# Shorter start-up and a rescheduled transit order in a hand-synchronised two-layer AdaLN kernel (modulation, first RMS sums, gate columns, scan and x-transpose slots)

A Trainium2 kernel in raw Bass, reviewed for correctness before it was run.

## The reference

~~~python
import numpy as np
import jax
import jax.numpy as jnp
def _softmax(x, axis=-1):
    return jax.nn.softmax(x, axis=axis)
def _gelu(x):
    return jax.nn.gelu(x, approximate=True)
def _silu(x):
    return jax.nn.silu(x)
def _sigmoid(x):
    return jax.nn.sigmoid(x)
def _layernorm(x, axis=-1, eps=1e-05):
    m = jnp.mean(x, axis=axis, keepdims=True)
    v = jnp.var(x, axis=axis, keepdims=True)
    return (x - m) / jnp.sqrt(v + eps)
def _scatter_add(tgt, idx, src, axis=0):
    return tgt.at[idx].add(src)
def _segment_sum(src, seg, n):
    return jax.ops.segment_sum(src, seg, n)
kernel_name = 'mk_adaln_d1_jaxref_r8_0d29f3'
def setup_inputs(seed: int=0):
    np.random.seed(seed)
    _w = jnp.asarray
    def _L0_attn_setup():
        import jax, jax.numpy as jnp
        import numpy as np
        EPS = 1.1920929e-07
        def _rms(x):
            return x * jax.lax.rsqrt(jnp.mean(x * x, axis=-1, keepdims=True) + EPS)
        key = jax.random.key(seed)
        k0, k1, k2, k3 = jax.random.split(key, 4)
        B, S, D, DFF = (4, 256, 256, 1024)
        x = jax.random.normal(k0, (B, S, D), dtype=jnp.float32)
        w_qkv = jax.random.normal(k1, (3 * D, D), dtype=jnp.float32) * 0.02
        w_swiglu = jax.random.normal(k2, (2 * DFF, D), dtype=jnp.float32) * 0.02
        w_out = jax.random.normal(k3, (D, DFF), dtype=jnp.float32) * 0.02
        return {'x': x, 'w_qkv': w_qkv, 'w_swiglu': w_swiglu, 'w_out': w_out}
    _L0_attn_in = _L0_attn_setup()
    def _L0_ffn_setup():
        import jax, jax.numpy as jnp
        import numpy as np
        DIM_IN = 256
        DIM_HIDDEN = 1024
        key = jax.random.key(seed)
        k_x, k_g, k_u, k_d = jax.random.split(key, 4)
        s_in = 1.0 / np.sqrt(DIM_IN)
        s_hid = 1.0 / np.sqrt(DIM_HIDDEN)
        x = jax.random.normal(k_x, (4, 256, DIM_IN), dtype=jnp.float32)
        w_gate = jax.random.uniform(k_g, (DIM_HIDDEN, DIM_IN), jnp.float32, -s_in, s_in)
        w_up = jax.random.uniform(k_u, (DIM_HIDDEN, DIM_IN), jnp.float32, -s_in, s_in)
        w_down = jax.random.uniform(k_d, (DIM_IN, DIM_HIDDEN), jnp.float32, -s_hid, s_hid)
        return {'x': x, 'w_gate': w_gate, 'w_up': w_up, 'w_down': w_down}
    _L0_ffn_in = _L0_ffn_setup()
    _L0_c = _w((lambda *s: np.random.randn(*s).astype(np.float32) * 0.05)(1, 256))
    _L0_wmod = _w((lambda *s: np.random.randn(*s).astype(np.float32) * 0.05)(256, 6 * 256) * 256 ** (-0.5))
    _d = {'L0_attn_x': _L0_attn_in['x'], 'L0_attn_w_qkv': _L0_attn_in['w_qkv'], 'L0_attn_w_swiglu': _L0_attn_in['w_swiglu'], 'L0_attn_w_out': _L0_attn_in['w_out'], 'L0_ffn_w_gate': _L0_ffn_in['w_gate'], 'L0_ffn_w_up': _L0_ffn_in['w_up'], 'L0_ffn_w_down': _L0_ffn_in['w_down'], 'L0_c': _L0_c, 'L0_wmod': _L0_wmod}
    _x0 = _d['L0_attn_x']
    _d['L0_attn_x'] = jax.random.normal(jax.random.fold_in(jax.random.key(seed), 1), (1, 2048, 256), dtype=_x0.dtype)
    del _x0
    return _d
def reference(L0_attn_x, L0_attn_w_qkv, L0_attn_w_swiglu, L0_attn_w_out, L0_ffn_w_gate, L0_ffn_w_up, L0_ffn_w_down, L0_c, L0_wmod):
    def _L0_attn_ref(x, w_qkv, w_swiglu, w_out):
        import jax, jax.numpy as jnp
        import numpy as np
        EPS = 1.1920929e-07
        def _rms(x):
            return x * jax.lax.rsqrt(jnp.mean(x * x, axis=-1, keepdims=True) + EPS)
        qkv = _rms(x) @ w_qkv.T
        q, k, v = jnp.split(qkv, 3, axis=-1)
        q = _rms(q)
        k = _rms(k)
        w = jnp.exp(k)
        kv_cum = jnp.cumsum(w * v, axis=1)
        w_cum = jnp.cumsum(w, axis=1)
        y = jax.nn.sigmoid(q) * (kv_cum / (w_cum + 1e-06))
        uv = y @ w_swiglu.T
        u, g = jnp.split(uv, 2, axis=-1)
        return x + u * jax.nn.silu(g) @ w_out.T
    def _L0_ffn_ref(x, w_gate, w_up, w_down):
        import jax, jax.numpy as jnp
        import numpy as np
        DIM_IN = 256
        DIM_HIDDEN = 1024
        gate = jnp.einsum('bsd,hd->bsh', x, w_gate)
        up = jnp.einsum('bsd,hd->bsh', x, w_up)
        gated = jax.nn.silu(gate) * up
        return jnp.einsum('bsh,dh->bsd', gated, w_down)
    x = L0_attn_x
    mod = (_silu(L0_c) @ L0_wmod).reshape(L0_c.shape[0], 6, 1, -1)
    sa, ca, ga, sb, cb, gb = (mod[:, 0], mod[:, 1], mod[:, 2], mod[:, 3], mod[:, 4], mod[:, 5])
    ga = (2 * (ga >= 0) - 1) * jnp.maximum(jnp.abs(ga), 0.25)
    gb = (2 * (gb >= 0) - 1) * jnp.maximum(jnp.abs(gb), 0.25)
    h = _layernorm(x, axis=-1) * (1 + ca) + sa
    x = x + ga * _L0_attn_ref(h, L0_attn_w_qkv, L0_attn_w_swiglu, L0_attn_w_out)
    h = _layernorm(x, axis=-1) * (1 + cb) + sb
    x = x + gb * _L0_ffn_ref(h, L0_ffn_w_gate, L0_ffn_w_up, L0_ffn_w_down)
    return x
_drawn_inputs = setup_inputs
def setup_inputs(seed=0):
    import zlib
    import numpy as np
    out = dict(_drawn_inputs(seed))
    spreads = {}
    factors = {'L0_attn_w_qkv': 8.0,
     'L0_attn_w_swiglu': 8.0,
     'L0_attn_w_out': 8.0,
     'L0_ffn_w_gate': 8.0,
     'L0_ffn_w_up': 8.0,
     'L0_ffn_w_down': 8.0}
    for name, (base, spread) in spreads.items():
        noise = np.random.default_rng([zlib.crc32(name.encode()), seed]).standard_normal(out[name].shape)
        drawn = base * np.exp(spread * noise) if base else spread * noise
        out[name] = jnp.asarray(drawn.astype(out[name].dtype))
    for name, factor in factors.items():
        out[name] = (out[name] * factor).astype(out[name].dtype)
    return out
~~~

## The kernel before

This version passed the check below.

Parts that the change does not touch are left out, as marked.

~~~python
import concourse.bass as bass
from concourse import mybir
from contextlib import ExitStack
P = 128
S, D, F = 2048, 256, 1024
CH = 512
NC = S // CH
TT = CH // P
KD = D // P
J = F // P
LN_EPS = 1e-05
RMS_EPS = 1.1920929e-07
CUM_EPS = 1e-06
GATE_MIN = 0.25
MIX, FFN = 0, 1
BLOCKS = [(MIX, 0)]
for _c in range(NC - 1):
    BLOCKS += [(MIX, _c + 1), (FFN, _c)]
BLOCKS.append((FFN, NC - 1))
NB = len(BLOCKS)
LN_EXP, SILU = "natural_log_exp_and_others", "silu_and_others"
LAG = 2
HS_SLOTS = LAG + 1
PROJECT_IN = {1: 2, 3: 3}
SCAN_IN = {0: 1, 2: 2, 4: 3}
SCAN_AT = {0: 2, 2: 1, 4: 1}
TRANSIT = [(w, 0) for w in "hkqvs"] + [(w, 1) for w in "hkqvs"]
for _b in range(1, NB + 1):
    _mix = BLOCKS[_b - 1][0] == MIX
    if _b in PROJECT_IN:
        TRANSIT += [("back", _b - 1)] + [(w, PROJECT_IN[_b]) for w in "hkq"]
        TRANSIT += [("x", BLOCKS[_b - 1][1])] * _mix + [("v", PROJECT_IN[_b])]
    else:
        TRANSIT += [("s", SCAN_IN.get(_b))] * (_b in SCAN_IN) + [("back", _b - 1)]
        TRANSIT += [("x", BLOCKS[_b - 1][1])] * _mix
PARTS = "kqv"
def turn(what, which):
    return TRANSIT.index((what, which))
def adaln_kernel(nc, x_d, c_d, wmod_d, wqkv_d, wmix_up_d, wmix_out_d, wffn_up_d, wffn_down_d, out_d):
    f32, f32r = mybir.dt.float32, mybir.dt.float32r
    ACT, ALU = mybir.ActivationFunctionType, mybir.AluOpType
    ctx = ExitStack()
    with ctx:
        at = [(nc.sbuf_base + 63) // 64 * 64]
        names = {}
        def place(name, shape, dt, offset=None):
            size = 4
            for n in shape[1:]:
# ... lines 49 to 85 left out
        ones_r = place("ones_r", [P, P], f32r)
        ones = place("ones", [P, P], f32, offset=names["x2_hi"])
        silu_c = place("silu_c", [P, KD], f32)
        silu_c_wide = place("silu_c_wide", [P, KD, P], f32, offset=names["x2_lo"])
        c_sb = place("c_sb", [P, KD], f32)
        cols = place("cols", [P, 6, KD], f32)
        col_t = place("col_t", [P, 2, KD], f32)
        stats = place("stats", [P, TT, 6], f32)
        mean_var = place("mean_var", [P, TT, 2], f32)
        rstd = place("rstd", [P, TT], f32)
        stats2 = place("stats2", [P, TT, 6], f32)
        mean_var2 = place("mean_var2", [P, TT, 2], f32)
        rstd2 = place("rstd2", [P, TT], f32)
# ... lines 99 to 104 left out
        def pb(name):
            return ctx.enter_context(nc.psum_tensor(name, [P, CH], f32))
# ... lines 107 to 113 left out
        def sem(name):
            return ctx.enter_context(nc.semaphore(name))
        c_in, wqkv_in = sem("c_in"), sem("wqkv_in")
        wmod_in = [sem(f"wmod_in{n}") for n in range(2)]
        tok_in = [sem(f"tok_in{n}") for n in range(NC)]
        up_in, down_in = ([sem(f"{n}_in{layer}") for layer in (MIX, FFN)] for n in ("up", "down"))
        consts, ident_ok, ones_ok = sem("consts"), sem("ident_ok"), sem("ones_ok")
        silu_c_ok, wide_ok = sem("silu_c_ok"), sem("wide_ok")
        mod_ps_ok, mod_ok, cols_ok = sem("mod_ps_ok"), sem("mod_ok"), sem("cols_ok")
        dve_step, pool_step, act_step = sem("dve_step"), sem("pool_step"), sem("act_step")
        wqkv_hi_ok, wqkv_lo_ok = sem("wqkv_hi_ok"), sem("wqkv_lo_ok")
        w_hi_ok = [sem(f"w_hi_ok{layer}") for layer in (MIX, FFN)]
        w_lo_ok = [[sem(f"w_lo_ok{layer}_{j}") for j in range(J)] for layer in (MIX, FFN)]
        stats_ok, rstd_ok, norm_ok = sem("stats_ok"), sem("rstd_ok"), sem("norm_ok")
        h_ok, h_sum_ok, h_rms_ok, hs_ok = sem("h_ok"), sem("h_sum_ok"), sem("h_rms_ok"), sem("hs_ok")
# ... lines 129 to 139 left out
        x2_fm_ok, x2_hi_ok, x2_lo_ok = sem("x2_fm_ok"), sem("x2_hi_ok"), sem("x2_lo_ok")
        final_ok, stored = sem("final_ok"), sem("stored")
        def sums_of_squares(engine, wait_ge, link, c):
            for n, (what, sq) in enumerate((("k", k_squares(c)), ("q", sq_q))):
                for f in range(KD):
                    wait_ge(tr_free[f], turn(what, c) + 1)
                if c >= 1:
                    wait_ge(tr_full[n], turn("s", c - 1) + 1)
                link(engine.tensor_tensor(sq[:, 0, :], sq[:, 0, :], sq[:, 1, :], ALU.add))
                link(engine.tensor_scalar(ss_hi[:, n, :], sq[:, 0, :], 1.0, 0.0, ALU.mult, ALU.add))
                engine.tensor_tensor(ss_lo[:, n, :], sq[:, 0, :], ss_hi[:, n, :].bitcast(f32), ALU.subtract).then_inc(ss_ok, 1)
        def split_lo(engine, wait_ge, layer, j):
            wait_ge(w_hi_ok[layer], 2 * j + 2)
# ... lines 153 to 158 left out
                wait_ge(y_hi_ok, KD * c + f + 1)
                engine.tensor_tensor(y_lo[:, f, :], v_fm[:, f, :], y_hi[:, f, :].bitcast(f32), ALU.subtract).then_inc(y_lo_ok, 1)
        block = ctx.enter_context(nc.Block())
        @block.sync
        def _(sp):
            sp.dma_start(c_sb[:, :], c_d).then_inc(c_in, 16)
            sp.dma_start(wmod[:, :, 0:2 * D], wmod_d[:, :, 0:2 * D]).then_inc(wmod_in[0], 16)
            tok_v = x_d.rearrange("a (c t p) d -> p (a c) t d", p=P, t=TT)
            sp.dma_start(tok[:, 0], tok_v[:, 0]).then_inc(tok_in[0], 16)
            sp.dma_start(wqkv_raw[:, :, :, :], wqkv_d).then_inc(wqkv_in, 16)
            sp.dma_start(wmod[:, :, 2 * D:6 * D], wmod_d[:, :, 2 * D:6 * D]).then_inc(wmod_in[1], 16)
            sp.dma_start(tok[:, 1], tok_v[:, 1]).then_inc(tok_in[1], 16)
            half = J // 2
            for n in range(2):
                sp.dma_start(up_raw[MIX][:, n * half:(n + 1) * half], wmix_up_d[:, n * half:(n + 1) * half]).then_inc(up_in[MIX], 16)
            sp.dma_start(down_raw[MIX][:, :, :], wmix_out_d).then_inc(down_in[MIX], 16)
            for n in range(2):
                sp.dma_start(up_raw[FFN][:, n * half:(n + 1) * half], wffn_up_d[:, n * half:(n + 1) * half]).then_inc(up_in[FFN], 16)
            sp.dma_start(down_raw[FFN][:, :, :], wffn_down_d).then_inc(down_in[FFN], 16)
            for c in range(2, NC):
                sp.dma_start(tok[:, c], tok_v[:, c]).then_inc(tok_in[c], 16)
            out_v = out_d.rearrange("a (c t p) d -> p (a c) t d", p=P, t=TT)
            for c in range(NC):
                for f in range(2):
                    sp.wait_ge(tr_free[f], turn("back", BLOCKS.index((FFN, c))) + 1)
                    sp.dma_start(out_v[:, c, 2 * f:2 * f + 2], tok[:, c, 2 * f:2 * f + 2]).then_inc(stored, 16)
            sp.wait_ge(stored, 16 * 2 * NC)
        @block.tensor
        def _(pe):
            def modulation():
                pe.wait_ge(wide_ok, KD)
                pe.wait_ge(wmod_in[0], 16)
                for k in range(KD):
                    last = nc.tensor.matmul(gate_ps[0][:, :], silu_c_wide[:, k, :], wmod[:, k, 0:2 * D], start=k == 0, stop=k == KD - 1)
                last.then_inc(mod_ps_ok, 1)
            def modulation_gate():
                pe.wait_ge(wmod_in[1], 16)
                for k in range(KD):
                    last = nc.tensor.matmul(gate_ps[1][:, 0:D], silu_c_wide[:, k, :], wmod[:, k, 2 * D:3 * D], start=k == 0, stop=k == KD - 1)
                last.then_inc(mod_ps_ok, 1)
            def modulation_columns():
                for m in range(2, 6):
                    for f in range(KD):
                        for k in range(KD):
                            col = m * D + f * P
                            last = nc.tensor.matmul(up_ps[0][:, m * KD + f:m * KD + f + 1], wmod[:, k, col:col + P],
                                                    silu_c[:, k:k + 1], start=k == 0, stop=k == KD - 1)
                last.then_inc(mod_ps_ok, 1)
            def transit_transpose(what, which, src):
                n = turn(what, which)
                for f in range(KD):
                    if n >= 1:
                        pe.wait_ge(tr_free[f], n)
                    for t in range(TT):
                        last = nc.tensor.transpose(tr_ps[f][:, t * P:(t + 1) * P], src[:, t, f * P:(f + 1) * P], ident[:, :])
                    last.then_inc(tr_full[f], 1)
            def transit_h(c):
                pe.wait_ge(hs_ok, c + 1)
                transit_transpose("h", c, hs_tok)
            def transit_x(c):
                pe.wait_ge(x2_ok, c + 1)
                transit_transpose("x", c, x2_tok)
            def transit_back(b):
                n = turn("back", b)
                pe.wait_ge(out_taken, KD * (b + 1))
                for g in range(2):
                    pe.wait_ge(tr_free[g], n)
                    for u in range(2):
                        for f in range(KD):
                            col = (u * KD + f) * P
                            tt = 2 * g + u
                            last = nc.tensor.transpose(tr_ps[g][:, col:col + P], out_fm[:, f, tt * P:(tt + 1) * P], ident[:, :])
                    last.then_inc(tr_full[g], 1)
            def project(what, c):
                part = PARTS.index(what)
                n = turn(what, c)
                if what == "k":
                    for f in range(KD):
                        pe.wait_ge(tr_free[f], turn("h", c) + 1)
                if c == 0:
                    pe.wait_ge(wqkv_lo_ok, part + 1)
                for f in range(KD):
                    pe.wait_ge(tr_free[f], n)
                    cols_f = slice(f * P, (f + 1) * P)
                    for k in range(KD):
                        nc.tensor.matmul(tr_ps[f][:, :], wqkv_hi[:, part, k, cols_f], h_hi[:, k, :], start=k == 0, stop=False)
                        nc.tensor.matmul(tr_ps[f][:, :], wqkv_hi[:, part, k, cols_f], h_lo[:, k, :], start=False, stop=False)
                        last = nc.tensor.matmul(tr_ps[f][:, :], wqkv_lo[:, part, k, cols_f], h_hi[:, k, :], start=False, stop=k == KD - 1)
                    last.then_inc(tr_full[f], 1)
            def sums(c):
                n = turn("s", c)
                for f in range(2):
                    pe.wait_ge(ss_ok, 2 * c + f + 1)
                    pe.wait_ge(tr_free[f], n)
                    nc.tensor.matmul(tr_ps[f][:, :], ones_r[:, :], ss_hi[:, f, :], start=True, stop=False)
                    nc.tensor.matmul(tr_ps[f][:, :], ones_r[:, :], ss_lo[:, f, :], start=False, stop=True).then_inc(tr_full[f], 1)
            def hidden_tile(t):
                b, j = divmod(t, J)
                layer, c = BLOCKS[b]
                src_hi, src_lo = (y_hi, y_lo) if layer == MIX else (x2_hi, x2_lo)
                if j == 0:
                    pe.wait_ge(y_lo_ok if layer == MIX else x2_lo_ok, KD * (c + 1))
                if c == 0:
                    pe.wait_ge(w_lo_ok[layer][j], 1)
                hi, lo = up_hi[layer], up_lo[layer]
                for which, bank, taken, full in ((1, gate_ps[t % 2], silu_ok, gate_full), (0, up_ps[t % 2], hid_ok, up_full)):
                    if t >= 2:
                        pe.wait_ge(taken, t - 1)
                    for k in range(KD):
                        nc.tensor.matmul(bank[:, :], hi[:, j, k, which, :], src_hi[:, k, :], start=k == 0, stop=False)
                        nc.tensor.matmul(bank[:, :], hi[:, j, k, which, :], src_lo[:, k, :], start=False, stop=False)
                        last = nc.tensor.matmul(bank[:, :], lo[:, j, k, which, :], src_hi[:, k, :], start=False, stop=k == KD - 1)
                    last.then_inc(full, 1)
            def down_tile(t):
                b, j = divmod(t, J)
                layer, c = BLOCKS[b]
                pe.wait_ge(hid_lo_ok, t + 1)
                if c == 0:
                    pe.wait_ge(w_lo_ok[layer][j], 2)
                if j == 0 and b >= 1:
                    pe.wait_ge(out_taken, KD * b)
                hi, lo = down_hi[layer], down_lo[layer]
                s = t % HS_SLOTS
                for f in range(KD):
# ... lines 283 to 285 left out
                    last = nc.tensor.matmul(out_ps[f][:, :], lo[:, j, cols_f], hid_hi[:, s, :], start=False, stop=j == J - 1)
                last.then_inc(down_done, 1)
            modulation()
            pe.wait_ge(ident_ok, 1)
            transit_h(0)
            modulation_gate()
            for what in "kqv":
                project(what, 0)
            pe.wait_ge(ones_ok, 1)
            sums(0)
            modulation_columns()
            pe.wait_ge(cols_ok, 1)
            for t in range(NB * J):
                b, j = divmod(t, J)
                hidden_tile(t)
                if t >= LAG:
                    down_tile(t - LAG)
                if b == 0:
                    if j == 0:
                        transit_h(1)
                    if j == 1:
                        project("k", 1)
                        project("q", 1)
                    if j == 2:
                        project("v", 1)
                        sums(1)
                elif b in PROJECT_IN:
                    c = PROJECT_IN[b]
                    if j == 2:
                        transit_back(b - 1)
                    if j == 3:
                        transit_h(c)
                    if j in (4, 5):
                        project("kq"[j - 4], c)
                    if j == 6 and BLOCKS[b - 1][0] == MIX:
                        transit_x(BLOCKS[b - 1][1])
                    if j == 7:
                        project("v", c)
                elif b in SCAN_IN:
                    if j == 0:
                        sums(SCAN_IN[b])
                    if j == 4:
                        transit_back(b - 1)
                    if j == 7:
                        transit_x(BLOCKS[b - 1][1])
                else:
                    if j == 2:
                        transit_back(b - 1)
                    if j == 6 and BLOCKS[b - 1][0] == MIX:
                        transit_x(BLOCKS[b - 1][1])
            for t in range(NB * J - LAG, NB * J):
# ... lines 337 to 339 left out
        def _(act):
            def take_h(c):
                n = turn("h", c)
                for f in range(KD):
                    act.wait_ge(tr_full[f], n + 1)
                    nc.scalar.activation(h_hi[:, f, :], tr_ps[f][:, :], ACT.Copy).then_inc(h_hi_ok, 1)
            def take_squares(what, c):
                dst, sq = (q_fm, sq_q) if what == "q" else (k_fm, k_squares(c))
                n = turn(what, c)
# ... lines 349 to 353 left out
                for f in range(KD):
                    act.wait_ge(tr_full[f], n + 1)
                    nc.scalar.activation(dst[:, f, :], tr_ps[f][:, :], ACT.Copy).then_inc(qkv_ok, 1)
                    nc.scalar.activation(sq[:, f, :], tr_ps[f][:, :], ACT.Square).then_inc(tr_free[f], 1)
            def take_v(c):
                n = turn("v", c)
                if c >= 1:
                    act.wait_ge(y_lo_ok, KD * c)
                for f in range(KD):
                    act.wait_ge(tr_full[f], n + 1)
                    nc.scalar.activation(v_fm[:, f, :], tr_ps[f][:, :], ACT.Copy).then_inc(tr_free[f], 1)
            def rms_factors(c):
                n = turn("s", c)
                r_k = k_squares(c)[:, 0, :]
                for f, r, done in ((0, r_k, rk_ok), (1, r_q, rq_ok)):
                    act.wait_ge(tr_full[f], n + 1)
                    nc.scalar.activation(r, tr_ps[f][:, :], ACT.Ln, scale=1.0 / D, bias=eps_col[:, :]).then_inc(tr_free[f], 1)
                    act.wait_ge(tr_free[f], n + 1)
                    nc.scalar.activation(r, r, ACT.Exp, scale=-0.5).then_inc(done, 1)
            def exp_k(c):
                for f in range(KD):
                    act.wait_ge(kn_ok, KD * c + f + 1)
                    nc.scalar.activation(k_fm[:, f, :], k_fm[:, f, :], ACT.Exp).then_inc(w_ok, 1)
            def exp_q(c):
                for f in range(KD):
                    act.wait_ge(qn_ok, KD * c + f + 1)
                    nc.scalar.activation(q_fm[:, f, :], q_fm[:, f, :], ACT.Exp, scale=-1.0).then_inc(e_ok, 1)
            def recip_guess(c):
                for f in range(KD):
                    act.wait_ge(den_ok, KD * c + f + 1)
                    nc.scalar.activation(k_fm[:, f, :], q_fm[:, f, :], ACT.Ln).then_inc(ln_ok, 1)
                    act.wait_ge(ln_ok, KD * c + f + 1)
                    nc.scalar.activation(k_fm[:, f, :], k_fm[:, f, :], ACT.Exp, scale=-1.0).then_inc(guess_ok, 1)
            def y_high(c):
                if c >= 1:
                    act.wait_ge(up_full, J * (BLOCKS.index((MIX, c - 1)) + 1))
                for f in range(KD):
                    act.wait_ge(y_ok, KD * c + f + 1)
                    nc.scalar.activation(y_hi[:, f, :], v_fm[:, f, :], ACT.Copy).then_inc(y_hi_ok, 1)
            def h_squares(c):
                act.wait_ge(h_ok, c + 1)
                if c >= 1:
                    act.wait_ge(qn_ok, KD * c)
                for t in range(TT):
                    last = nc.scalar.activation(hs_tok[:, t, :], h_tok[:, t, :], ACT.Square, accum_out=h_sum[:, t:t + 1])
                last.then_inc(h_sum_ok, 1)
            def take_out(b):
                layer, c = BLOCKS[b]
                if b >= 1:
                    act.wait_ge(tr_full[1], turn("back", b - 1) + 1)
                    if BLOCKS[b - 1][0] == MIX:
                        act.wait_ge(x2_lo_ok, KD * (BLOCKS[b - 1][1] + 1))
                act.wait_ge(down_done, J * (b + 1))
                gate = cols[:, 2 if layer == MIX else 5, :]
                for f in range(KD):
                    nc.scalar.activation(out_fm[:, f, :], out_ps[f][:, :], ACT.Copy, scale=gate[:, f:f + 1]).then_inc(out_taken, 1)
            def take_x(c):
                n = turn("x", c)
                for f in range(KD):
                    act.wait_ge(tr_full[f], n + 1)
                    nc.scalar.activation(x2_fm[:, f, :], tr_ps[f][:, :], ACT.Identity, scale=cols[:, 4, f:f + 1],
                                         bias=cols[:, 3, f:f + 1]).then_inc(tr_free[f], 1)
                if c >= 1:
                    act.wait_ge(up_full, J * (BLOCKS.index((FFN, c - 1)) + 1))
                for f in range(KD):
                    act.wait_ge(tr_free[f], n + 1)
                    nc.scalar.activation(x2_hi[:, f, :], x2_fm[:, f, :], ACT.Copy).then_inc(x2_hi_ok, 1)
            def split_hi(layer, j):
                nc.scalar.activation(up_hi[layer][:, j], up_raw[layer][:, j], ACT.Copy).then_inc(w_hi_ok[layer], 1)
                nc.scalar.activation(down_hi[layer][:, j], down_raw[layer][:, j], ACT.Copy).then_inc(w_hi_ok[layer], 1)
            def silu_tile(t):
                act.wait_ge(gate_full, t + 1)
                if t >= 2:
                    act.wait_ge(hid_lo_ok, t - 1)
                nc.scalar.activation(hid[:, t % 2, :], gate_ps[t % 2][:, :], ACT.Silu).then_inc(silu_ok, 1)
            def hi_tile(t):
                act.wait_ge(hid_ok, t + 1)
                if t >= HS_SLOTS:
                    act.wait_ge(down_done, t - HS_SLOTS + 1)
                nc.scalar.activation(hid_hi[:, t % HS_SLOTS, :], hid[:, t % 2, :], ACT.Copy).then_inc(hid_hi_ok, 1)
            act.wait_ge(c_in, 16)
            nc.scalar.activation(silu_c[:, :], c_sb[:, :], ACT.Silu).then_inc(silu_c_ok, 1)
# ... lines 436 to 438 left out
            act.wait_ge(wqkv_in, 16)
            for part in range(3):
                nc.scalar.activation(wqkv_hi[:, part], wqkv_raw[:, part], ACT.Copy).then_inc(wqkv_hi_ok, 1)
            take_h(0)
            take_squares("k", 0)
            take_squares("q", 0)
            take_v(0)
            rms_factors(0)
            exp_k(0)
            exp_q(0)
            act.wait_ge(up_in[MIX], 32)
            act.wait_ge(down_in[MIX], 16)
            for j in range(J // 2):
                split_hi(MIX, j)
            recip_guess(0)
            nc.scalar.preload_act_table_set(SILU)
            y_high(0)
            h_squares(1)
            for j in range(J // 2, J):
                split_hi(MIX, j)
            act.wait_ge(cols_ok, 1)
            for t in range(NB * J + 1):
                b, j = divmod(t, J)
                if t < NB * J:
                    silu_tile(t)
                if t >= 1:
                    hi_tile(t - 1)
# ... lines 466 to 486 left out
                    if j in (SCAN_AT[b], SCAN_AT[b] + 1, SCAN_AT[b] + 3):
                        nc.scalar.preload_act_table_set(SILU)
                    if j == SCAN_AT[b] + 4:
                        y_high(SCAN_IN[b])
                if b == 0:
                    continue
                if j == 0 and b - 1 in SCAN_IN and b >= 2:
                    take_x(BLOCKS[b - 2][1])
                if j == 1:
                    take_out(b - 1)
                if b == 1:
                    if j == 0:
                        act.wait_ge(up_in[FFN], 32)
                        act.wait_ge(down_in[FFN], 16)
                    split_hi(FFN, j)
                if b in PROJECT_IN:
                    c = PROJECT_IN[b]
                    if j == 2:
                        h_squares(c)
                    if j == 3:
                        take_h(c)
                    if j in (4, 5):
                        take_squares("kq"[j - 4], c)
                    if j == 7:
                        take_v(c)
                if b not in SCAN_IN and j == 6 and BLOCKS[b - 1][0] == MIX:
                    take_x(BLOCKS[b - 1][1])
            take_out(NB - 1)
        @block.vector
        def _(dve):
            steps = [0]
            def link(ins):
                steps[0] += 1
                ins.then_inc(dve_step, 1)
                dve.wait_ge(dve_step, steps[0])
            def token_stats(src, st, mv, done):
# ... lines 523 to 525 left out
                for t in range(TT):
                    last = nc.vector.bn_aggr(mv[:, t, :], st[:, t, :])
                last.then_inc(done, 1)
            def normalise(dst, src, mv, rs, rs_ok, n, done):
                dve.wait_ge(rs_ok, n)
                for t in range(TT):
                    last = nc.vector.tensor_scalar(dst[:, t, :], src[:, t, :], mv[:, t, 0:1], rs[:, t:t + 1], ALU.subtract, ALU.mult)
                last.then_inc(done, 1)
            def ln1_stats(c):
                dve.wait_ge(tok_in[c], 16)
# ... lines 536 to 541 left out
            def take_h(c):
                for f in range(KD):
                    dve.wait_ge(h_hi_ok, KD * c + f + 1)
                    nc.vector.tensor_tensor(h_lo[:, f, :], tr_ps[f][:, :], h_hi[:, f, :].bitcast(f32), ALU.subtract).then_inc(tr_free[f], 1)
            def k_norm(c):
                dve.wait_ge(rk_ok, c + 1)
                r_k = k_squares(c)[:, 0, :]
                for f in range(KD):
                    nc.vector.tensor_tensor(k_fm[:, f, :], k_fm[:, f, :], r_k, ALU.mult).then_inc(kn_ok, 1)
            def scan(c, f):
                dve.wait_ge(w_ok, KD * c + f + 1)
# ... lines 553 to 559 left out
            def denominator(c, f):
                dve.wait_ge(e_ok, KD * c + f + 1)
                nc.vector.scalar_tensor_tensor(out=q_fm[:, f, :], in0=q_fm[:, f, :], scalar=1.0, in1=k_fm[:, f, :],
                                               op0=ALU.add, op1=ALU.mult).then_inc(den_ok, 1)
            def reciprocal(c, f):
                dve.wait_ge(guess_ok, KD * c + f + 1)
# ... lines 566 to 568 left out
                nc.vector.scalar_tensor_tensor(out=v_fm[:, f, :], in0=v_fm[:, f, :], scalar=-1.0, in1=q_fm[:, f, :],
                                               op0=ALU.mult, op1=ALU.mult).then_inc(y_ok, 1)
            def take_back(b):
                layer, c = BLOCKS[b]
# ... lines 573 to 575 left out
                for g in range(2):
                    dve.wait_ge(tr_full[g], n + 1)
                    rows = tok[:, c, 2 * g:2 * g + 2, :].rearrange("p t d -> p (t d)")
                    nc.vector.tensor_tensor(rows, tr_ps[g][:, :], rows, ALU.add).then_inc(tr_free[g], 1)
                if layer == FFN:
                    return
                for g in range(2):
                    dve.wait_ge(tr_free[g], n + 1)
                token_stats(tok[:, c], stats2, mean_var2, stats2_ok)
                if c >= 1:
                    for f in range(KD):
                        dve.wait_ge(tr_full[f], turn("x", c - 1) + 1)
                normalise(x2_tok, tok[:, c], mean_var2, rstd2, rstd2_ok, c + 1, x2_ok)
            def take_x(c):
# ... lines 590 to 592 left out
            def mul_tile(t):
                dve.wait_ge(silu_ok, t + 1)
                dve.wait_ge(up_full, t + 1)
                nc.vector.tensor_tensor(hid[:, t % 2, :], up_ps[t % 2][:, :], hid[:, t % 2, :], ALU.mult).then_inc(hid_ok, 1)
            def lo_tile(t):
                dve.wait_ge(hid_hi_ok, t + 1)
# ... lines 599 to 603 left out
            nc.vector.memset(carry[:, 1, :], 0.0)
            nc.vector.memset(ones_r[:, :].bitcast(f32), 1.0).then_inc(ones_ok, 1)
            link(nc.vector.memset(ones[:, :], 1.0))
            nc.vector.memset(minus_half[:, :], -0.5).then_inc(consts, 1)
            dve.wait_ge(silu_c_ok, 1)
            for k in range(KD):
                nc.vector.tensor_scalar(silu_c_wide[:, k, :], ones[:, :], silu_c[:, k:k + 1], None, ALU.mult).then_inc(wide_ok, 1)
            dve.wait_ge(tok_in[0], 16)
            token_stats(tok[:, 0], stats, mean_var, stats_ok)
            dve.wait_ge(mod_ps_ok, 1)
            nc.vector.tensor_copy(mod_shift[:, :], gate_ps[0][:, 0:D])
            link(nc.vector.tensor_scalar(mod_scale[:, :], gate_ps[0][:, D:2 * D], 1.0, None, ALU.add))
            normalise(h_tok, tok[:, 0], mean_var, rstd, rstd_ok, 1, norm_ok)
            dve.wait_ge(norm_ok, 1)
            wide = mod_scale[:, :].unsqueeze(1).to_broadcast([P, TT, D])
            link(nc.vector.tensor_tensor(h_tok[:, :, :], h_tok[:, :, :], wide, ALU.mult))
            wide = mod_shift[:, :].unsqueeze(1).to_broadcast([P, TT, D])
            nc.vector.tensor_tensor(h_tok[:, :, :], h_tok[:, :, :], wide, ALU.add).then_inc(h_ok, 1)
            dve.wait_ge(h_rms_ok, 1)
            for t in range(TT):
                last = nc.vector.tensor_scalar(hs_tok[:, t, :], h_tok[:, t, :], h_rms[:, t:t + 1], None, ALU.mult)
            last.then_inc(hs_ok, 1)
            for part in range(3):
                dve.wait_ge(wqkv_hi_ok, part + 1)
                nc.vector.tensor_tensor(wqkv_lo[:, part], wqkv_raw[:, part], wqkv_hi[:, part].bitcast(f32), ALU.subtract).then_inc(wqkv_lo_ok, 1)
            take_h(0)
            def gate_of(dst, src, tmp):
                link(nc.vector.tensor_scalar(tmp, src, 0.0, 2.0, ALU.is_ge, ALU.mult))
                link(nc.vector.tensor_scalar(dst, src, GATE_MIN, None, ALU.max))
                link(nc.vector.scalar_tensor_tensor(out=dst, in0=src, scalar=-1.0, in1=dst, op0=ALU.mult, op1=ALU.max))
                return nc.vector.scalar_tensor_tensor(out=dst, in0=tmp, scalar=-1.0, in1=dst, op0=ALU.add, op1=ALU.mult)
            dve.wait_ge(mod_ps_ok, 2)
            gate_of(gate_tok[:, :], gate_ps[1][:, 0:D], out_fm[:, 0, 0:D]).then_inc(mod_ok, 1)
            ln1_stats(1)
            sums_of_squares(nc.vector, dve.wait_ge, link, 0)
            ln1_normalise(1)
            k_norm(0)
            for f in range(KD):
                scan(0, f)
                denominator(0, f)
            dve.wait_ge(mod_ps_ok, 3)
            col_ps = up_ps[0][:, 0:6 * KD].rearrange("p (m f) -> p m f", f=KD)
            link(gate_of(cols[:, 2, :], col_ps[:, 2, :], col_t[:, 0, :]))
            link(gate_of(cols[:, 5, :], col_ps[:, 5, :], col_t[:, 1, :]))
            nc.vector.tensor_copy(cols[:, 3, :], col_ps[:, 3, :])
            nc.vector.tensor_scalar(cols[:, 4, :], col_ps[:, 4, :], 1.0, None, ALU.add).then_inc(cols_ok, 1)
            for f in range(KD):
                reciprocal(0, f)
            y_low(nc.vector, dve.wait_ge, 0)
            for t in range(NB * J + 1):
                b, j = divmod(t, J)
                if t < NB * J:
                    mul_tile(t)
                if t >= 1:
                    lo_tile(t - 1)
                if b == NB:
                    break
                if b in SCAN_IN:
# ... lines 662 to 664 left out
                    if b == 0 and j == 1:
                        sums_of_squares(nc.vector, dve.wait_ge, link, c)
                    if j == SCAN_AT[b]:
                        k_norm(c)
# ... lines 669 to 672 left out
                        if j == SCAN_AT[b] + 3:
                            reciprocal(c, f)
                if b == 0:
                    if j < 4:
                        split_lo(nc.vector, dve.wait_ge, MIX, j + 4)
                    continue
                if j == 0 and b - 1 in SCAN_IN and b >= 2:
                    take_x(BLOCKS[b - 2][1])
                if b in PROJECT_IN:
                    if j == 0:
                        ln1_stats(PROJECT_IN[b])
                        ln1_normalise(PROJECT_IN[b])
                    if j == 3:
                        take_h(PROJECT_IN[b])
                if j == (6 if b in SCAN_IN else 2):
                    take_back(b - 1)
                if b not in SCAN_IN and j == 6 and BLOCKS[b - 1][0] == MIX:
                    take_x(BLOCKS[b - 1][1])
            take_back(NB - 1)
        @block.gpsimd
        def _(pool):
            steps = [0]
            def link(ins):
                steps[0] += 1
                ins.then_inc(pool_step, 1)
# ... lines 698 to 710 left out
            def modulate(c):
                pool.wait_ge(norm_ok, c + 1)
                wide = mod_scale[:, :].unsqueeze(1).to_broadcast([P, TT, D])
                link(nc.gpsimd.tensor_tensor(h_tok[:, :, :], h_tok[:, :, :], wide, ALU.mult))
                wide = mod_shift[:, :].unsqueeze(1).to_broadcast([P, TT, D])
                nc.gpsimd.tensor_tensor(h_tok[:, :, :], h_tok[:, :, :], wide, ALU.add).then_inc(h_ok, 1)
            def scale_by_rms(c):
                pool.wait_ge(h_rms_ok, c + 1)
                for t in range(TT):
                    last = nc.gpsimd.tensor_scalar(hs_tok[:, t, :], h_tok[:, t, :], h_rms[:, t:t + 1], 0.0, ALU.mult, ALU.add)
                last.then_inc(hs_ok, 1)
            def residual(c):
                pool.wait_ge(mod_ok, 1)
                pool.wait_ge(hs_ok, c + 1)
                wide = gate_tok[:, :].unsqueeze(1).to_broadcast([P, TT, D])
                link(nc.gpsimd.tensor_tensor(h_tok[:, :, :], h_tok[:, :, :], wide, ALU.mult))
                nc.gpsimd.tensor_tensor(tok[:, c], tok[:, c], h_tok[:, :, :], ALU.add).then_inc(resid_ok, 1)
            def q_norm(c):
                pool.wait_ge(rq_ok, c + 1)
                for f in range(KD):
                    nc.gpsimd.tensor_tensor(q_fm[:, f, :], q_fm[:, f, :], r_q, ALU.mult).then_inc(qn_ok, 1)
            link(nc.gpsimd.memset(ident[:, :], 0.0))
            nc.gpsimd.affine_select(out=ident[:, :], in_=ident[:, :], compare_op=ALU.not_equal, fill=1.0, base=0,
# ... lines 734 to 770 left out
def kernel(L0_attn_x, L0_attn_w_qkv, L0_attn_w_swiglu, L0_attn_w_out, L0_ffn_w_gate, L0_ffn_w_up, L0_ffn_w_down, L0_c, L0_wmod):
# ... lines 772 to 788 left out
    ins = [nc.dram_tensor(n, a.shape, f32, kind="ExternalInput").ap() for n, a in arrays.items()]
    out = nc.dram_tensor("out", (1, S, D), f32, kind="ExternalOutput").ap()
# ... lines 791 to 793 left out
~~~

## The change

The change shortens the path to the first hidden tile. Scale and shift come from two separate matmul groups, the first chunk is modulated in halves, and the first RMS sums go to the idle `out_ps` banks so the v projection can overlap them. The modulation columns are copied from PSUM to SBUF by ScalarE, which frees `up_ps[0]` early and lets VectorE build `cols` after the first `y_low`. In the steady loop the scan, h/k/q projections and deferred x transposes move one tile later, and `TRANSIT` is rebuilt to match.

~~~diff
--- before.py
+++ after.py
@@ -22,18 +22,20 @@
 LAG = 2
 HS_SLOTS = LAG + 1
 PROJECT_IN = {1: 2, 3: 3}
 SCAN_IN = {0: 1, 2: 2, 4: 3}
-SCAN_AT = {0: 2, 2: 1, 4: 1}
-TRANSIT = [(w, 0) for w in "hkqvs"] + [(w, 1) for w in "hkqvs"]
+SCAN_AT = {0: 2, 2: 2, 4: 2}
+TRANSIT = [(w, 0) for w in "hkqv"] + [(w, 1) for w in "hkqvs"]
 for _b in range(1, NB + 1):
-    _mix = BLOCKS[_b - 1][0] == MIX
+    _x = [("x", BLOCKS[_b - 1][1])] * (BLOCKS[_b - 1][0] == MIX)
+    if _b - 1 in SCAN_IN and _b > 1:
+        TRANSIT.append(("x", BLOCKS[_b - 2][1]))
     if _b in PROJECT_IN:
-        TRANSIT += [("back", _b - 1)] + [(w, PROJECT_IN[_b]) for w in "hkq"]
-        TRANSIT += [("x", BLOCKS[_b - 1][1])] * _mix + [("v", PROJECT_IN[_b])]
+        TRANSIT += [("back", _b - 1)] + [(w, PROJECT_IN[_b]) for w in "hkq"] + _x + [("v", PROJECT_IN[_b])]
+    elif _b in SCAN_IN:
+        TRANSIT += [("s", SCAN_IN[_b]), ("back", _b - 1)]
     else:
-        TRANSIT += [("s", SCAN_IN.get(_b))] * (_b in SCAN_IN) + [("back", _b - 1)]
-        TRANSIT += [("x", BLOCKS[_b - 1][1])] * _mix
+        TRANSIT += [("back", _b - 1)] + _x
 PARTS = "kqv"
 def turn(what, which):
     return TRANSIT.index((what, which))
 def adaln_kernel(nc, x_d, c_d, wmod_d, wqkv_d, wmix_up_d, wmix_out_d, wffn_up_d, wffn_down_d, out_d):
@@ -88,8 +90,9 @@
         silu_c = place("silu_c", [P, KD], f32)
         silu_c_wide = place("silu_c_wide", [P, KD, P], f32, offset=names["x2_lo"])
         c_sb = place("c_sb", [P, KD], f32)
         cols = place("cols", [P, 6, KD], f32)
+        col_sb = place("col_sb", [P, 6 * KD], f32)
         col_t = place("col_t", [P, 2, KD], f32)
         stats = place("stats", [P, TT, 6], f32)
         mean_var = place("mean_var", [P, TT, 2], f32)
         rstd = place("rstd", [P, TT], f32)
@@ -118,9 +121,10 @@
         tok_in = [sem(f"tok_in{n}") for n in range(NC)]
         up_in, down_in = ([sem(f"{n}_in{layer}") for layer in (MIX, FFN)] for n in ("up", "down"))
         consts, ident_ok, ones_ok = sem("consts"), sem("ident_ok"), sem("ones_ok")
         silu_c_ok, wide_ok = sem("silu_c_ok"), sem("wide_ok")
-        mod_ps_ok, mod_ok, cols_ok = sem("mod_ps_ok"), sem("mod_ok"), sem("cols_ok")
+        mod_ps_ok, mod_ok, col_sb_ok, cols_ok = (sem(n) for n in ("mod_ps_ok", "mod_ok", "col_sb_ok", "cols_ok"))
+        sum_full, sum_free = sem("sum_full"), sem("sum_free")
         dve_step, pool_step, act_step = sem("dve_step"), sem("pool_step"), sem("act_step")
         wqkv_hi_ok, wqkv_lo_ok = sem("wqkv_hi_ok"), sem("wqkv_lo_ok")
         w_hi_ok = [sem(f"w_hi_ok{layer}") for layer in (MIX, FFN)]
         w_lo_ok = [[sem(f"w_lo_ok{layer}_{j}") for j in range(J)] for layer in (MIX, FFN)]
@@ -142,9 +146,11 @@
         def sums_of_squares(engine, wait_ge, link, c):
             for n, (what, sq) in enumerate((("k", k_squares(c)), ("q", sq_q))):
                 for f in range(KD):
                     wait_ge(tr_free[f], turn(what, c) + 1)
-                if c >= 1:
+                if c == 1:
+                    wait_ge(sum_full, n + 1)
+                if c >= 2:
                     wait_ge(tr_full[n], turn("s", c - 1) + 1)
                 link(engine.tensor_tensor(sq[:, 0, :], sq[:, 0, :], sq[:, 1, :], ALU.add))
                 link(engine.tensor_scalar(ss_hi[:, n, :], sq[:, 0, :], 1.0, 0.0, ALU.mult, ALU.add))
                 engine.tensor_tensor(ss_lo[:, n, :], sq[:, 0, :], ss_hi[:, n, :].bitcast(f32), ALU.subtract).then_inc(ss_ok, 1)
@@ -161,11 +167,11 @@
         block = ctx.enter_context(nc.Block())
         @block.sync
         def _(sp):
             sp.dma_start(c_sb[:, :], c_d).then_inc(c_in, 16)
-            sp.dma_start(wmod[:, :, 0:2 * D], wmod_d[:, :, 0:2 * D]).then_inc(wmod_in[0], 16)
             tok_v = x_d.rearrange("a (c t p) d -> p (a c) t d", p=P, t=TT)
             sp.dma_start(tok[:, 0], tok_v[:, 0]).then_inc(tok_in[0], 16)
+            sp.dma_start(wmod[:, :, 0:2 * D], wmod_d[:, :, 0:2 * D]).then_inc(wmod_in[0], 16)
             sp.dma_start(wqkv_raw[:, :, :, :], wqkv_d).then_inc(wqkv_in, 16)
             sp.dma_start(wmod[:, :, 2 * D:6 * D], wmod_d[:, :, 2 * D:6 * D]).then_inc(wmod_in[1], 16)
             sp.dma_start(tok[:, 1], tok_v[:, 1]).then_inc(tok_in[1], 16)
             half = J // 2
@@ -187,15 +193,16 @@
         def _(pe):
             def modulation():
                 pe.wait_ge(wide_ok, KD)
                 pe.wait_ge(wmod_in[0], 16)
-                for k in range(KD):
-                    last = nc.tensor.matmul(gate_ps[0][:, :], silu_c_wide[:, k, :], wmod[:, k, 0:2 * D], start=k == 0, stop=k == KD - 1)
-                last.then_inc(mod_ps_ok, 1)
+                for m in (1, 0):
+                    for k in range(KD):
+                        last = nc.tensor.matmul(gate_ps[m][:, 0:D], silu_c_wide[:, k, :], wmod[:, k, m * D:(m + 1) * D], start=k == 0, stop=k == KD - 1)
+                    last.then_inc(mod_ps_ok, 1)
             def modulation_gate():
                 pe.wait_ge(wmod_in[1], 16)
                 for k in range(KD):
-                    last = nc.tensor.matmul(gate_ps[1][:, 0:D], silu_c_wide[:, k, :], wmod[:, k, 2 * D:3 * D], start=k == 0, stop=k == KD - 1)
+                    last = nc.tensor.matmul(up_ps[1][:, 0:D], silu_c_wide[:, k, :], wmod[:, k, 2 * D:3 * D], start=k == 0, stop=k == KD - 1)
                 last.then_inc(mod_ps_ok, 1)
             def modulation_columns():
                 for m in range(2, 6):
                     for f in range(KD):
@@ -244,8 +251,12 @@
                         nc.tensor.matmul(tr_ps[f][:, :], wqkv_hi[:, part, k, cols_f], h_hi[:, k, :], start=k == 0, stop=False)
                         nc.tensor.matmul(tr_ps[f][:, :], wqkv_hi[:, part, k, cols_f], h_lo[:, k, :], start=False, stop=False)
                         last = nc.tensor.matmul(tr_ps[f][:, :], wqkv_lo[:, part, k, cols_f], h_hi[:, k, :], start=False, stop=k == KD - 1)
                     last.then_inc(tr_full[f], 1)
+            def sum_first(f):
+                pe.wait_ge(ss_ok, f + 1)
+                nc.tensor.matmul(out_ps[f][:, :], ones_r[:, :], ss_hi[:, f, :], start=True, stop=False)
+                nc.tensor.matmul(out_ps[f][:, :], ones_r[:, :], ss_lo[:, f, :], start=False, stop=True).then_inc(sum_full, 1)
             def sums(c):
                 n = turn("s", c)
                 for f in range(2):
                     pe.wait_ge(ss_ok, 2 * c + f + 1)
@@ -288,14 +299,17 @@
             modulation()
             pe.wait_ge(ident_ok, 1)
             transit_h(0)
             modulation_gate()
-            for what in "kqv":
-                project(what, 0)
+            project("k", 0)
+            project("q", 0)
             pe.wait_ge(ones_ok, 1)
-            sums(0)
+            sum_first(0)
+            project("v", 0)
+            sum_first(1)
             modulation_columns()
-            pe.wait_ge(cols_ok, 1)
+            pe.wait_ge(mod_ok, 1)
+            pe.wait_ge(col_sb_ok, 1)
             for t in range(NB * J):
                 b, j = divmod(t, J)
                 hidden_tile(t)
                 if t >= LAG:
@@ -308,27 +322,27 @@
                         project("q", 1)
                     if j == 2:
                         project("v", 1)
                         sums(1)
+                elif j == 0 and b - 1 in SCAN_IN and b > 1:
+                    transit_x(BLOCKS[b - 2][1])
                 elif b in PROJECT_IN:
                     c = PROJECT_IN[b]
                     if j == 2:
                         transit_back(b - 1)
-                    if j == 3:
+                    if j == 4:
                         transit_h(c)
-                    if j in (4, 5):
-                        project("kq"[j - 4], c)
+                    if j in (5, 6):
+                        project("kq"[j - 5], c)
                     if j == 6 and BLOCKS[b - 1][0] == MIX:
                         transit_x(BLOCKS[b - 1][1])
                     if j == 7:
                         project("v", c)
                 elif b in SCAN_IN:
-                    if j == 0:
+                    if j == 1:
                         sums(SCAN_IN[b])
                     if j == 4:
                         transit_back(b - 1)
-                    if j == 7:
-                        transit_x(BLOCKS[b - 1][1])
                 else:
                     if j == 2:
                         transit_back(b - 1)
                     if j == 6 and BLOCKS[b - 1][0] == MIX:
@@ -362,15 +376,22 @@
                 for f in range(KD):
                     act.wait_ge(tr_full[f], n + 1)
                     nc.scalar.activation(v_fm[:, f, :], tr_ps[f][:, :], ACT.Copy).then_inc(tr_free[f], 1)
             def rms_factors(c):
-                n = turn("s", c)
                 r_k = k_squares(c)[:, 0, :]
                 for f, r, done in ((0, r_k, rk_ok), (1, r_q, rq_ok)):
-                    act.wait_ge(tr_full[f], n + 1)
-                    nc.scalar.activation(r, tr_ps[f][:, :], ACT.Ln, scale=1.0 / D, bias=eps_col[:, :]).then_inc(tr_free[f], 1)
-                    act.wait_ge(tr_free[f], n + 1)
+                    if c == 0:
+                        act.wait_ge(sum_full, f + 1)
+                        nc.scalar.activation(r, out_ps[f][:, :], ACT.Ln, scale=1.0 / D, bias=eps_col[:, :]).then_inc(sum_free, 1)
+                        act.wait_ge(sum_free, f + 1)
+                    else:
+                        n = turn("s", c)
+                        act.wait_ge(tr_full[f], n + 1)
+                        nc.scalar.activation(r, tr_ps[f][:, :], ACT.Ln, scale=1.0 / D, bias=eps_col[:, :]).then_inc(tr_free[f], 1)
+                        act.wait_ge(tr_free[f], n + 1)
                     nc.scalar.activation(r, r, ACT.Exp, scale=-0.5).then_inc(done, 1)
+                    if c == 0 and f == 0:
+                        take_v(0)
             def exp_k(c):
                 for f in range(KD):
                     act.wait_ge(kn_ok, KD * c + f + 1)
                     nc.scalar.activation(k_fm[:, f, :], k_fm[:, f, :], ACT.Exp).then_inc(w_ok, 1)
@@ -390,20 +411,24 @@
                 for f in range(KD):
                     act.wait_ge(y_ok, KD * c + f + 1)
                     nc.scalar.activation(y_hi[:, f, :], v_fm[:, f, :], ACT.Copy).then_inc(y_hi_ok, 1)
             def h_squares(c):
-                act.wait_ge(h_ok, c + 1)
+                act.wait_ge(h_ok, 1 if c == 0 else c + 2)
                 if c >= 1:
                     act.wait_ge(qn_ok, KD * c)
                 for t in range(TT):
+                    if c == 0 and t == TT // 2:
+                        act.wait_ge(h_ok, 2)
                     last = nc.scalar.activation(hs_tok[:, t, :], h_tok[:, t, :], ACT.Square, accum_out=h_sum[:, t:t + 1])
                 last.then_inc(h_sum_ok, 1)
             def take_out(b):
                 layer, c = BLOCKS[b]
                 if b >= 1:
                     act.wait_ge(tr_full[1], turn("back", b - 1) + 1)
                     if BLOCKS[b - 1][0] == MIX:
                         act.wait_ge(x2_lo_ok, KD * (BLOCKS[b - 1][1] + 1))
+                else:
+                    act.wait_ge(cols_ok, 1)
                 act.wait_ge(down_done, J * (b + 1))
                 gate = cols[:, 2 if layer == MIX else 5, :]
                 for f in range(KD):
                     nc.scalar.activation(out_fm[:, f, :], out_ps[f][:, :], ACT.Copy, scale=gate[:, f:f + 1]).then_inc(out_taken, 1)
@@ -441,12 +466,13 @@
                 nc.scalar.activation(wqkv_hi[:, part], wqkv_raw[:, part], ACT.Copy).then_inc(wqkv_hi_ok, 1)
             take_h(0)
             take_squares("k", 0)
             take_squares("q", 0)
-            take_v(0)
             rms_factors(0)
             exp_k(0)
             exp_q(0)
+            act.wait_ge(mod_ps_ok, 4)
+            nc.scalar.activation(col_sb[:, :], up_ps[0][:, 0:6 * KD], ACT.Copy).then_inc(col_sb_ok, 1)
             act.wait_ge(up_in[MIX], 32)
             act.wait_ge(down_in[MIX], 16)
             for j in range(J // 2):
                 split_hi(MIX, j)
@@ -455,9 +481,8 @@
             y_high(0)
             h_squares(1)
             for j in range(J // 2, J):
                 split_hi(MIX, j)
-            act.wait_ge(cols_ok, 1)
             for t in range(NB * J + 1):
                 b, j = divmod(t, J)
                 if t < NB * J:
                     silu_tile(t)
@@ -489,9 +514,9 @@
                     if j == SCAN_AT[b] + 4:
                         y_high(SCAN_IN[b])
                 if b == 0:
                     continue
-                if j == 0 and b - 1 in SCAN_IN and b >= 2:
+                if j == 1 and b - 1 in SCAN_IN and b >= 2:
                     take_x(BLOCKS[b - 2][1])
                 if j == 1:
                     take_out(b - 1)
                 if b == 1:
@@ -502,12 +527,12 @@
                 if b in PROJECT_IN:
                     c = PROJECT_IN[b]
                     if j == 2:
                         h_squares(c)
-                    if j == 3:
+                    if j == 4:
                         take_h(c)
-                    if j in (4, 5):
-                        take_squares("kq"[j - 4], c)
+                    if j in (5, 6):
+                        take_squares("kq"[j - 5], c)
                     if j == 7:
                         take_v(c)
                 if b not in SCAN_IN and j == 6 and BLOCKS[b - 1][0] == MIX:
                     take_x(BLOCKS[b - 1][1])
@@ -609,17 +634,18 @@
             for k in range(KD):
                 nc.vector.tensor_scalar(silu_c_wide[:, k, :], ones[:, :], silu_c[:, k:k + 1], None, ALU.mult).then_inc(wide_ok, 1)
             dve.wait_ge(tok_in[0], 16)
             token_stats(tok[:, 0], stats, mean_var, stats_ok)
+            normalise(h_tok, tok[:, 0], mean_var, rstd, rstd_ok, 1, norm_ok)
             dve.wait_ge(mod_ps_ok, 1)
-            nc.vector.tensor_copy(mod_shift[:, :], gate_ps[0][:, 0:D])
-            link(nc.vector.tensor_scalar(mod_scale[:, :], gate_ps[0][:, D:2 * D], 1.0, None, ALU.add))
-            normalise(h_tok, tok[:, 0], mean_var, rstd, rstd_ok, 1, norm_ok)
-            dve.wait_ge(norm_ok, 1)
-            wide = mod_scale[:, :].unsqueeze(1).to_broadcast([P, TT, D])
-            link(nc.vector.tensor_tensor(h_tok[:, :, :], h_tok[:, :, :], wide, ALU.mult))
-            wide = mod_shift[:, :].unsqueeze(1).to_broadcast([P, TT, D])
-            nc.vector.tensor_tensor(h_tok[:, :, :], h_tok[:, :, :], wide, ALU.add).then_inc(h_ok, 1)
+            link(nc.vector.tensor_scalar(mod_scale[:, :], gate_ps[1][:, 0:D], 1.0, None, ALU.add))
+            for g in range(2):
+                half_h = h_tok[:, g * TT // 2:(g + 1) * TT // 2, :]
+                link(nc.vector.tensor_tensor(half_h, half_h, mod_scale[:, :].unsqueeze(1).to_broadcast([P, TT // 2, D]), ALU.mult))
+                if g == 0:
+                    dve.wait_ge(mod_ps_ok, 2)
+                    link(nc.vector.tensor_copy(mod_shift[:, :], gate_ps[0][:, 0:D]))
+                nc.vector.tensor_tensor(half_h, half_h, mod_shift[:, :].unsqueeze(1).to_broadcast([P, TT // 2, D]), ALU.add).then_inc(h_ok, 1)
             dve.wait_ge(h_rms_ok, 1)
             for t in range(TT):
                 last = nc.vector.tensor_scalar(hs_tok[:, t, :], h_tok[:, t, :], h_rms[:, t:t + 1], None, ALU.mult)
             last.then_inc(hs_ok, 1)
@@ -631,26 +657,26 @@
                 link(nc.vector.tensor_scalar(tmp, src, 0.0, 2.0, ALU.is_ge, ALU.mult))
                 link(nc.vector.tensor_scalar(dst, src, GATE_MIN, None, ALU.max))
                 link(nc.vector.scalar_tensor_tensor(out=dst, in0=src, scalar=-1.0, in1=dst, op0=ALU.mult, op1=ALU.max))
                 return nc.vector.scalar_tensor_tensor(out=dst, in0=tmp, scalar=-1.0, in1=dst, op0=ALU.add, op1=ALU.mult)
-            dve.wait_ge(mod_ps_ok, 2)
-            gate_of(gate_tok[:, :], gate_ps[1][:, 0:D], out_fm[:, 0, 0:D]).then_inc(mod_ok, 1)
+            dve.wait_ge(mod_ps_ok, 3)
+            gate_of(gate_tok[:, :], up_ps[1][:, 0:D], out_fm[:, 0, 0:D]).then_inc(mod_ok, 1)
             ln1_stats(1)
             sums_of_squares(nc.vector, dve.wait_ge, link, 0)
             ln1_normalise(1)
             k_norm(0)
             for f in range(KD):
                 scan(0, f)
                 denominator(0, f)
-            dve.wait_ge(mod_ps_ok, 3)
-            col_ps = up_ps[0][:, 0:6 * KD].rearrange("p (m f) -> p m f", f=KD)
-            link(gate_of(cols[:, 2, :], col_ps[:, 2, :], col_t[:, 0, :]))
-            link(gate_of(cols[:, 5, :], col_ps[:, 5, :], col_t[:, 1, :]))
-            nc.vector.tensor_copy(cols[:, 3, :], col_ps[:, 3, :])
-            nc.vector.tensor_scalar(cols[:, 4, :], col_ps[:, 4, :], 1.0, None, ALU.add).then_inc(cols_ok, 1)
             for f in range(KD):
                 reciprocal(0, f)
             y_low(nc.vector, dve.wait_ge, 0)
+            dve.wait_ge(col_sb_ok, 1)
+            col_m = col_sb[:, :].rearrange("p (m f) -> p m f", f=KD)
+            link(gate_of(cols[:, 2, :], col_m[:, 2, :], col_t[:, 0, :]))
+            link(gate_of(cols[:, 5, :], col_m[:, 5, :], col_t[:, 1, :]))
+            nc.vector.tensor_copy(cols[:, 3, :], col_m[:, 3, :])
+            nc.vector.tensor_scalar(cols[:, 4, :], col_m[:, 4, :], 1.0, None, ALU.add).then_inc(cols_ok, 1)
             for t in range(NB * J + 1):
                 b, j = divmod(t, J)
                 if t < NB * J:
                     mul_tile(t)
@@ -675,15 +701,15 @@
                 if b == 0:
                     if j < 4:
                         split_lo(nc.vector, dve.wait_ge, MIX, j + 4)
                     continue
-                if j == 0 and b - 1 in SCAN_IN and b >= 2:
+                if j == 1 and b - 1 in SCAN_IN and b >= 2:
                     take_x(BLOCKS[b - 2][1])
                 if b in PROJECT_IN:
                     if j == 0:
                         ln1_stats(PROJECT_IN[b])
                         ln1_normalise(PROJECT_IN[b])
-                    if j == 3:
+                    if j == 4:
                         take_h(PROJECT_IN[b])
                 if j == (6 if b in SCAN_IN else 2):
                     take_back(b - 1)
                 if b not in SCAN_IN and j == 6 and BLOCKS[b - 1][0] == MIX:
~~~

## The check

The check is the build for the chip, then a run in the instruction-level simulator with its race detector on. The run must end, and the outputs must be finite and agree with the reference within bounds. The ways it can end:

A. it passes
B. a data race: two accesses to the same memory (SBUF, PSUM or DRAM) that nothing orders, a PSUM bank conflict among them
C. a semaphore race: a wait that different increments can meet, or an increment or clear that is not ordered with a wait and can change what the wait sees
D. deadlock or hang: instructions wait on each other for ever, whether the build finds the cycle, the simulator stops, or the run times out
E. NaN or inf turns up in an output or on the way
F. wrong values: finite, but they differ from the reference by more than the check allows
G. a read of memory that was never written or still holds another tile's data, or an access out of bounds
H. the build refuses the kernel: no space, an operand or instruction that the hardware rules do not allow, or a check of the builder such as low-precision accumulation
I. the chip stops the program with an error

## The review, before the run

**Transit order.** The new `TRANSIT` expands to h0 k0 q0 v0, h1 k1 q1 v1 s1, back0 h2 k2 q2 x0 v2, s2 back1, x1 back2 h3 k3 q3 v3, s3 back3, x2 back4, back5 x3, back6, back7.
- TensorE issues exactly this order: x1 at b=3 j=0, x2 at b=5 j=0, `sums` at j=1, h/k/q at j=4/5/6.
- Each entry adds one to each `tr_free[f]`. s0 is gone from the list and `sum_first` does not touch `tr_ps`. Safe.

**x slots.** At b=3 j=1 ScalarE runs `take_x(1)` and then `take_out(2)`.
- `take_out(2)` waits `x2_lo_ok` >= 4, which VectorE supplies in its own j=1 trip. That trip needs `silu_ok` >= 26, `up_full` >= 26, `hid_hi_ok` >= 25 and, in its `take_x(1)`, `x2_hi_ok` >= 4, none of which waits on `take_out(2)`, so there is no cycle.
- `x2_hi` reuse waits `up_full` >= 24, and `x2_tok` reuse waits `turn("x", c - 1) + 1`. Safe.

**Scan at j=2.** `sums(2)` at b=2 j=1 needs `tr_free` >= 15, which v2 supplies. `y_high(2)` moves to j=6. It needs `y_ok` from VectorE's j=5 trip, so it does not depend on `take_back(1)`. Safe on the visible lines.

**h_ok.** VectorE adds two for chunk 0, and Pool adds one per later chunk after `norm_ok`. Waits are 1, then 2 at `t == TT // 2`, then `c + 2`. The halves are slices 0:2 and 2:4, so ScalarE's reads and VectorE's writes are disjoint. Safe.

**mod_ps_ok.** TensorE adds scale=1, shift=2, gate=3, columns=4. Waits are 1, 2 and 3 on VectorE and 4 on ScalarE. m=1 is `ca` and m=0 is `sa`, matching the reference. Safe.

**Dropped `norm_ok` wait.** The linked `mod_scale` instruction follows `normalise` on VectorE, and the earlier passing code already relied on in-order completion. Safe.

**out_ps.** ScalarE's `Ln` reads precede its `col_sb` copy, and TensorE waits `pe.wait_ge(col_sb_ok, 1)` before any `down_tile`. `sum_free` is 1 and 2 against waits 1 and 2. `take_v(0)` needs v0, which TensorE issues between the two sums, so there is no cycle.

**up_ps[1] and gate_ps.** `pe.wait_ge(mod_ok, 1)` covers VectorE's reads before the hidden tiles overwrite these banks. Safe.

**cols.** `take_out(0)` waits `cols_ok`, and `take_x(0)` follows it on ScalarE. Safe.

**ss_hi and ss_lo reuse.** Chunk 1 waits `sum_full` >= n+1, and later chunks wait on the previous s turn. Safe. An unseen `turn("s", 0)` would stop the build, but none is visible.

**Initialisation of the column bank.** This place deserves the least trust. `modulation_columns` runs `for m in range(2, 6)` and writes `up_ps[0][:, m * KD + f:m * KD + f + 1]`. With KD=2 that is columns 4 to 11.
- The old VectorE code viewed `up_ps[0][:, 0:6 * KD]` but read only m = 2, 3, 4 and 5.
- The new copy is `nc.scalar.activation(col_sb[:, :], up_ps[0][:, 0:6 * KD], ACT.Copy)`, which reads columns 0 to 11.
- Nothing in the visible TensorE program writes columns 0 to 3 first. Scale and shift go to `gate_ps`, the gate goes to `up_ps[1]`, and `hidden_tile(0)` comes after the copy.
- The PSUM page of the Trainium skill says a `first_mm` matmul clears only written bits over the bank, not data, so `start` does not initialise these columns.
- In the simulator those four columns are NaN on every partition, and the copy puts NaN into `col_sb[:, 0:4]`.
- VectorE uses only `col_m[:, 2..5]`, so the final output would be clean. The failure depends on the simulator objecting to the read or to the non-finite result on the way. A check of final outputs alone would let it pass.
- The read should have been `2 * KD:6 * KD`.

**Numerics.** The arithmetic is unchanged, and the first sums use the same hi/lo matmuls.

Chances: A 0.19, B 0.05, C 0.02, D 0.04, E 0.38, F 0.02, G 0.27, H 0.02, I 0.01.

Forecast: E

## The result

The version read memory that it had not written, or went out of bounds.

~~~text
RuntimeError: Attempt to read data for psum tensor up_ps0 (id: 3) accessed memory that's partially uninitialized
~~~

## The repair

A later version passed the same check. Against the failing version:

~~~diff
--- before.py
+++ after.py
@@ -465,19 +465,19 @@
             for part in range(3):
                 nc.scalar.activation(wqkv_hi[:, part], wqkv_raw[:, part], ACT.Copy).then_inc(wqkv_hi_ok, 1)
             take_h(0)
             take_squares("k", 0)
             take_squares("q", 0)
             rms_factors(0)
             exp_k(0)
             exp_q(0)
             act.wait_ge(mod_ps_ok, 4)
-            nc.scalar.activation(col_sb[:, :], up_ps[0][:, 0:6 * KD], ACT.Copy).then_inc(col_sb_ok, 1)
+            nc.scalar.activation(col_sb[:, 2 * KD:], up_ps[0][:, 2 * KD:6 * KD], ACT.Copy).then_inc(col_sb_ok, 1)
             act.wait_ge(up_in[MIX], 32)
             act.wait_ge(down_in[MIX], 16)
             for j in range(J // 2):
                 split_hi(MIX, j)
             recip_guess(0)
             nc.scalar.preload_act_table_set(SILU)
             y_high(0)
             h_squares(1)
             for j in range(J // 2, J):
~~~

## Why

**The fault.** ScalarE reads four PSUM columns that no instruction shown writes before it. The line is `nc.scalar.activation(col_sb[:, :], up_ps[0][:, 0:6 * KD], ACT.Copy).then_inc(col_sb_ok, 1)`.

With `D = 256` and `P = 128`, `KD` is 2, so the read covers columns 0 to 11 of `up_ps[0]`.

The writer is `modulation_columns`. It runs `for m in range(2, 6)` and each matmul group writes `up_ps[0][:, m * KD + f:m * KD + f + 1]`. For m=2 these are columns 4 and 5, and for m=5 they are columns 10 and 11. Eight columns are written, and columns 0 to 3 are not.

**Nothing else fills them in time.** `modulation()` writes `gate_ps[1]` and `gate_ps[0]`, and `modulation_gate()` writes `up_ps[1]`. The first `hidden_tile`, which fills the whole of `up_ps[0]`, comes after `pe.wait_ge(col_sb_ok, 1)`, and that semaphore is raised by the copy itself. The order is therefore fixed: columns 4 to 11 are written, the copy reads 0 to 11, and only later is the full bank written.

The wait `act.wait_ge(mod_ps_ok, 4)` is correct. It orders the copy after the last column group, but it cannot order it after a write that does not exist.

**The message.** "psum tensor up_ps0" is the source of the copy, and "partially uninitialized" fits 4 of 12 columns. The read was refused.

**Where the range came from.** The version before had the same span in `col_ps = up_ps[0][:, 0:6 * KD].rearrange(...)`. That was only a view, and the instructions then read `col_ps[:, 2, :]` to `col_ps[:, 5, :]`, which are columns 4 to 11. The change turned the span of the view into an operand that is actually read.

**The repair.** One line changes: the copy becomes `col_sb[:, 2 * KD:]` from `up_ps[0][:, 2 * KD:6 * KD]`. Both sides are now 8 columns wide, and the read equals the written range exactly. `col_sb[:, 0:4]` stays unwritten, but VectorE reads only `col_m[:, 2, :]` to `col_m[:, 5, :]`, which are again columns 4 to 11.

This is a cure of the read rather than a way round the check, because no needed value was missing and no unwritten one is read any more. The other lines printed in the repair are context.

**What the runs decide.** The passing run also shows that the complaint was not about columns 4 to 11. Each group there begins with `start=k == 0`, and those columns are read without objection once the span is narrowed. The rest of the change, including the new `TRANSIT` order, the `out_ps` sums and the halved modulation, is untouched by the repair and passes with it.

**Not settled.** The message names the tensor, but neither the instruction nor the columns. The failing line is known because the repair changes it alone. Whether the simulator would also have reported the NaN, had it allowed the read, is not shown (not run).

## On a chip

Probably only the checker objects. The Trainium skill's PSUM page says that PSUM keeps what the previous kernel left and that a fresh process reads 0.0, so the copy would move stale values or zeros into `col_sb[:, 0:4]`, and the printed code reads only columns 4 to 11 of `col_sb`. This rests on that page and the code; no chip run is shown.

## The review in hindsight

The review named the cause, with the right column count, the right line and the range that the repair uses, but it chose E and gave G only 0.27.

The step that went wrong is "In the simulator those four columns are NaN on every partition, and the copy puts NaN into `col_sb[:, 0:4]`." It assumed that the read would be let through and that its result would then be judged. The review itself had named both possibilities: "The failure depends on the simulator objecting to the read or to the non-finite result on the way."

The order of events favours G. The copy must read columns 0 to 3 before any NaN can reach `col_sb`, so a check on the read comes first. A read of memory that was never written is also G by its own wording. The code alone does not say whether the simulator checks reads or results, so the choice could not be certain, but the earlier event deserved the larger share.

The lines on `TRANSIT`, `h_ok`, `mod_ps_ok`, `out_ps` and `cols` agree with the later version, which keeps that code and passes.

## What to carry to other kernels

When a PSUM-to-SBUF copy replaces direct reads of a view, take its range from the columns that the matmuls write, not from the span of the view. Expand the writer's index formula with real numbers at both ends of its loop, and compare it with the copy's slice. A correct semaphore wait says nothing about elements that have no writer, and a read of unwritten PSUM can stop the simulator's run even if nothing uses those elements.
